# A change to a kernel

A Trainium2 kernel in raw Bass. Each change is traced through the code before it is run; then its result is given, and at the end why.

## The inputs

The reference program's inputs, by name, type and shape:

~~~text
x: float32 [1250, 1024]
src: int32 [40000]
dst: int32 [40000]
L0_gnn_W1: float32 [1024, 1500]
L0_gnn_b1: float32 [1500]
L0_gnn_W2: float32 [1500, 1024]
L0_gnn_b2: float32 [1024]
L0_ffn_W: float32 [1024, 1024]
L0_ffn_Wp: float32 [256, 1024]
L0_ffn_bp: float32 [256]
L0_ffn_sim: float32 [256, 4]
L0_ffn_temp: float32 [1]
L0_ffn_Wd0: float32 [1, 1024]
L0_ffn_Wu0: float32 [1024, 1]
L0_ffn_Wd1: float32 [2, 1024]
L0_ffn_Wu1: float32 [1024, 2]
L0_ffn_Wd2: float32 [4, 1024]
L0_ffn_Wu2: float32 [1024, 4]
L0_ffn_Wd3: float32 [8, 1024]
L0_ffn_Wu3: float32 [1024, 8]
~~~

## The kernel

This version passes the check below. Parts that the changes do not touch are left out, as marked.

~~~python
from contextlib import ExitStack
from math import ceil, floor, sqrt
import numpy as np
import concourse.bass as bass
from concourse import mybir
ALU = mybir.AluOpType
ACT = mybir.ActivationFunctionType
F32 = mybir.dt.float32
F16 = mybir.dt.float16
I32 = mybir.dt.int32
AX_X = mybir.AxisListType.X
P = 128
N = 1250
D = 1024
MID = 1500
# ... lines 16 to 22 left out
NT = -(-N // P)
FT = D // P
MT = -(-MID // P)
W = 16
NWIN = NT * P // W
SUP = 2 * W
# ... lines 29 to 32 left out
CG = -(-NCH // P)
CROWS = CG * P
DSPLIT = [(0, 417), (417, 417), (834, 416)]
# ... lines 36 to 41 left out
KG = 7
KROW = 8
# ... lines 44 to 49 stand in the diff
OVER = (SPAN - 1) * NT
OWN = SUP * NT
WBANK, WBANKS = 4, 4
# ... lines 53 to 55 left out
def rows(t, n):
    return min(P, n - t * P)
# ... lines 58 to 103 left out
                for g in range(b1 - 1, max(b0, POOL_LO) - 1, -1))
SQ_A = 4
# ... lines 106 to 112 stand in the diff
            return ctx.enter_context(nc.sbuf_tensor(name, shape, dt))
        def sem(name):
            return ctx.enter_context(nc.semaphore(name))
        adj = sb("adj", [P, NT, NT * P], F16)
        arena2 = sb("arena2", [P, 2 * NT * D + NT * NT * P], F16)
        arena3 = sb("arena3", [P, SLOTS * 2048], F16)
# ... lines 119 to 122 left out
            def take(self, n, dt=F16):
                words = n * (2 if dt != F16 else 1)
                v = self.arena[:, self.at:self.at + words]
                self.at += words
                assert self.at <= self.size, (self.at, self.size)
                return v if dt == F16 else v.bitcast(dt)
# ... lines 129 to 136 left out
        c = Carve(arena2, A2)
        c.take(2 * NT * D)
# ... lines 139 to 145 stand in the diff
        wpd_hi = c.take(FT * PD).rearrange("p (k n) -> p k n", k=FT)
        c = Carve(arena3, A3)
# ... lines 148 to 154 stand in the diff
        at = c.at
        rest2 = c.take(NT * NT * P).rearrange("p (t d) -> p t d", t=NT)
        c.at = at
# ... lines 158 to 160 left out
        at = c.at
# ... lines 162 to 167 left out
        c.at = -(-c.at // 8) * 8
# ... lines 169 to 173 left out
        dst_i, src_i, max_i, diff_i, up_i, low_i, sq_i = (c.take(CROWS, I32).rearrange("p (j e) -> p j e", j=CG)
                                                          for _ in range(7))
        key_slow = arena4[:, at:at + KEYS]
# ... lines 177 to 183 stand in the diff
        gT = c.take(NT * P).rearrange("p (t d) -> p t d", t=NT)
        res = [c.take(D, F32) for _ in range(2)]
# ... lines 186 to 188 left out
        wu_raw = c.take(D, F32)
        wu = c.take(D)
        stage = sb("stage", [P, 2, D], F32)
# ... lines 192 to 197 stand in the diff
        big16 = sb("big16", [P, 2 * P + 2], F16)
        ident16 = big16[:, P:2 * P]
# ... lines 200 to 215 left out
        ends, over13, odd, badc = col(2 * CG), col(CG), col(5 * CG), col(2)
# ... lines 217 to 236 left out
        norms = sm(8)
        bound, pw, ipw, coef = sm(8), sm(8), sm(8), sm(8)
        zcoef, ocoef = sm(NT), sm(NT)
        stats, mv, lnr = sm(12), sm(2), sm(4)
        W1_, B1_, T1_, W2_, H_, PD_, WW_, WU_ = range(8)
        Z_, G_ = B1_, T1_
        C_H, C_P, C_B, C_L = range(4)
# ... lines 244 to 246 left out
        pss, pnorm, gmax, gsum, pscale = (gate[:, 7 + i].rearrange("p t e -> p (t e)")[:, 0:NT] for i in range(5))
        simss, simr, tempv = gate[:, 12, 0], gate[:, 12, 1], gate[:, 12, 2, 0:1]
# ... lines 249 to 254 stand in the diff
            def __getitem__(self, name):
                if name not in S:
                    S[name] = sem(name)
# ... lines 258 to 264 stand in the diff
        class Link:
            def __init__(self, eng, s):
                self.eng, self.s, self.n = eng, S_[s], 0
            def __call__(self, ins):
                self.n += 1
                ins.then_inc(self.s, 1)
                self.eng.wait_ge(self.s, self.n)
# ... lines 272 to 287 stand in the diff
        for i in range(len(loads)):
# ... lines 289 to 294 left out
        def loaded(eng, i):
            b, number = at_buffer[i]
            eng.wait_ge(stage_in[b], 16 * number)
            return buffers[b]
        def stage_freed(eng, i):
# ... lines 300 to 316 stand in the diff
            else:
                link(eng.reciprocal(out, root))
# ... lines 319 to 339 left out
        def _(sp):
            sp.dma_start(dst_i[:], dst_rows.rearrange("(j p) e -> p j e", p=P)).then_inc(S_["dst_in"], 16)
            sp.dma_start(src_i[:], src_rows.rearrange("(j p) e -> p j e", p=P)).then_inc(S_["src_in"], 16)
            sp.dma_start(line16[:], line).then_inc(S_["line_in"], 16)
            def load_x(t):
                m = rows(t, N)
                sp.dma_start(x_raw[0:m, t, :], x[t * P:t * P + m, :]).then_inc(x_in[t], 16)
# ... lines 347 to 351 left out
            def load(i):
                kind, a, k, c0, n = loads[i]
                b = at_buffer[i][0]
                if before[i] is not None:
                    stage_freed(sp, before[i])
# ... lines 357 to 362 stand in the diff
            load_x(NT - 2)
            sp.wait_ge(S_["feat_ones"], 1)
            sp.wait_ge(S_["feat_made_a"], 2)
            sp.wait_ge(S_["feat_made_v"], 1)
# ... lines 367 to 372 left out
            sp.wait_ge(S_["flag_set"], 1)
            bad = sp.value_load(flag_i[0:1, 0:1], min_val=0, max_val=P)
            with sp.If(bad == 0):
                for q in range(FBUFS, NF):
                    sp.wait_ge(S_["score_made"], step_of(FSLOT * (NF - 1 - (q - FBUFS))) + 1)
                    load_features(q)
            with sp.Else():
                sp.wait_ge(S_["flag_set"], 1)
# ... lines 381 to 390 stand in the diff
            gp.wait_ge(S_["cleared"], 1)
# ... lines 392 to 436 left out
            with gp.If(bad == 0):
# ... lines 438 to 447 left out
                gp.sem_inc(S_["spilled"], 16)
            with gp.Else():
# ... lines 450 to 454 left out
                        x_val(g)
# ... lines 456 to 472 stand in the diff
            gp.dma_start(bp_bc[:], bp.partition_broadcast(P)).then_inc(S_["sim_in"], 16)
# ... lines 474 to 485 left out
            gp.tensor_tensor(wu[32:64, :], wu_raw[32:64, :], wu[32:64, :], ALU.subtract).then_inc(S_["wu_done"], 1)
# ... lines 487 to 498 left out
        def _(dve):
# ... lines 500 to 599 left out
                def take(u):
                    dve.wait_ge(S_["mains_done"], marks_to(LAST_CHUNK[u]))
                    ins = V.tensor_copy(adj_window(u), own_part(wbank(u)))
                    if u:
                        ins = V.tensor_copy(carry[:, u, :], wbank(u)[:, 0:OVER])
                    ins.then_inc(S_["adj_v"], 1)
# ... lines 606 to 688 left out
                    link(ins)
# ... lines 690 to 702 stand in the diff
                f, (n0, n) = i // 3, DSPLIT[i % 3]
                if i % 3 == 0:
                    dve.wait_ge(S_["t1_mm"], f + 1)
                if i == 0:
                    dve.wait_ge(S_["bcast_used"], 3)
                if i >= 2:
                    dve.wait_ge(S_["t1_lo"], i - 1)
                V.tensor_tensor(val[:, i % 2, 0:n], bank[3 * (f % 2) + i % 3][:, 0:n], row_bc[:, n0:n0 + n], ALU.mult)\
                    .then_inc(S_["t1_val"], 1)
            def t1_lo(i):
                f, (n0, n) = i // 3, DSPLIT[i % 3]
                dve.wait_ge(S_["t1_hi"], i + 1)
                V.tensor_tensor(t1T[1][:, f, n0:n0 + n], val[:, i % 2, 0:n], t1T[0][:, f, n0:n0 + n], ALU.subtract)\
                    .then_inc(S_["t1_lo"], 1)
            n1 = [i for i, l in enumerate(loads) if l[0] == "split" and l[1] == "W1"]
# ... lines 718 to 729 left out
            t1_lo(3 * FT - 1)
            norms_ready(2)
# ... lines 732 to 755 stand in the diff
                                        ALU.mult, ALU.mult))
            pow2(zc, link)
            link(V.tensor_tensor(coef[:, 6:7], ipw[:, H_:H_ + 1], ipw[:, W2_:W2_ + 1], ALU.mult))
# ... lines 759 to 771 stand in the diff
            pow2(slice(G_, G_ + 1), link)
            pow2(slice(PD_, WW_ + 1), link)
# ... lines 774 to 827 left out
            def sim_products(t):
                m = rows(t, N)
                dve.wait_ge(S_["p_val"], t + 1)
                for e in range(NEXP):
                    if t:
                        dve.wait_ge(S_["dots_made"], NEXP * (t - 1) + e + 1)
                    V.tensor_tensor_reduce(out=scratch[0:m, e, :], in0=pr[0:m, t, :], in1=sim_bc[0:m, e, :],
                                           scale=1.0, scalar=0.0, op0=ALU.mult, op1=ALU.add,
# ... lines 836 to 892 left out
            def add_product(t, product, first):
                m = rows(t, N)
                q = 4 * ((t + 1) % 2) + (2 if product == "l_mm" else 0)
                scale = coef[0:m, C_L:C_L + 1] if product == "l_mm" else coef[0:m, C_B:C_B + 1]
# ... lines 897 to 918 left out
            for t in range(NT):
                first, second = ("b_mm", "l_mm") if t < 2 else ("l_mm", "b_mm")
# ... lines 921 to 924 left out
        def _(act):
            A = nc.scalar.activation
# ... lines 927 to 933 left out
            def square(i):
                kind, a, k, c0, n = loads[i]
                m = rows(k, nrows[a])
                ss = {"W1": w1_ss, "W2": w2_ss, "W": w_ss, "Wpd": wpd_ss}[a]
                q = 2 * k + c0 // HALF if a == "W1" else k
                src = loaded(act, i)
                note_free()
                A(junk[0:m, 0:n], src[0:m, 0:n], ACT.Square, accum_out=ss[0:m, q:q + 1])\
                    .then_inc(S_["stage_sq"], 1)
                noted("stage_sq", squares[i + 1])
# ... lines 944 to 947 left out
            def norm(n, q0, q1):
                act.wait_ge(S_["norm_sum"], n)
                A(norms[:, q0:q1], bank[7][:, 0:q1 - q0], ACT.Sqrt).then_inc(S_["norm_done"], 1)
            def split_hi(i):
                kind, a, k, c0, n = loads[i]
                m = rows(k, nrows[a])
                hi, lo, p = places(a, k, c0)
                src = loaded(act, i)[0:m, 0:n]
# ... lines 956 to 961 stand in the diff
                    A(last_root[:, g:g + 1], d, ACT.Sqrt)
                A(degv[:, g:g + 1], d, ACT.Copy).then_inc(S_["degree_out"], 1)
            def source_hi(g):
# ... lines 965 to 969 left out
                A(xs_hi[0:m, g, :], x_raw[0:m, g, :], ACT.Copy).then_inc(S_["xhi_made"], 1)
            def take(u):
                act.wait_ge(S_["mains_done"], marks_to(LAST_CHUNK[u]))
                A(adj_window(u), own_part(wbank(u)), ACT.Copy)
                A(carry[:, u, :], wbank(u)[:, 0:OVER], ACT.Copy).then_inc(S_["adj_a"], 1)
            def take_rest(u, from_bank, number):
                act.wait_ge(S_["sub_done"], number)
                A(rest_window(u), slow_window(from_bank), ACT.Copy).then_inc(S_["rest_made"], 1)
# ... lines 978 to 1052 left out
            n1 = [i for i, l in enumerate(loads) if l[0] == "split" and l[1] == "W1"]
            for f in range(FT):
                for j in range(3):
                    i, (n0, n) = 3 * f + j, DSPLIT[j]
                    act.wait_ge(S_["t1_val"], i + 1)
                    A(t1T[0][:, f, n0:n0 + n], val[:, i % 2, 0:n], ACT.Copy).then_inc(S_["t1_hi"], 1)
# ... lines 1059 to 1065 left out
                if f == 2:
# ... lines 1067 to 1069 left out
                    A(junk[:, 0:MT], b1c, ACT.Square, accum_out=sums[:, B1_:B1_ + 1]).then_inc(S_["norm_in"], 1)
# ... lines 1071 to 1074 left out
                for i in W1_AT.get(f, ()):
                    split_hi(n1[i])
# ... lines 1077 to 1088 stand in the diff
                    act.wait_ge(S_["spilled"], 16)
                for j in range(3):
                    i, (n0, n) = 3 * mt + j, DSPLIT[j]
                    if i >= 2:
                        act.wait_ge(S_["h_lo"], i - 1)
                    A(val[0:m, i % 2, 0:n], bank[3 * (mt % 2) + j][0:m, 0:n], ACT.Relu, bias=b1s[0:m, mt:mt + 1],
                      scale=coef[0:m, C_H:C_H + 1]).then_inc(S_["h_val"], 1)
                    act.wait_ge(S_["h_val"], i + 1)
                    A(hT[0][0:m, mt, n0:n0 + n], val[0:m, i % 2, 0:n], ACT.Copy).then_inc(S_["h_hi"], 1)
                    act.wait_ge(S_["h_hi"], i + 1)
                    note_free()
# ... lines 1100 to 1144 stand in the diff
                    noted("norm_in", 5)
            norm(5, PD_, WW_ + 1)
# ... lines 1147 to 1155 left out
            for t in range(NT):
                m = rows(t, N)
                act.wait_ge(S_["ln_var"], t + 1)
                A(lnr[0:m, 0:1], mv[0:m, 1:2], ACT.Sqrt, bias=eps_c[0:m, :]).then_inc(S_["ln_std"], 1)
                act.wait_ge(S_["ln_coef"], t + 1)
                if t == 0:
                    act.wait_ge(S_["z_lo"], 2 * NT)
                else:
                    act.wait_ge(S_["yt_mm"], 2 * t)
                A(val[0:m, :, :].rearrange("p a b -> p (a b)"), x2[0:m, t, :], ACT.Identity, bias=lnr[0:m, 3:4],
                  scale=lnr[0:m, 2:3]).then_inc(S_["y_made"], 1)
# ... lines 1167 to 1204 left out
        def _(pe):
            T = nc.tensor
# ... lines 1207 to 1210 left out
            T.matmul(bank[6][:, 0:2 * CG].rearrange("p (k j) -> p k j", k=2)[:, :, 0:CG - 1], corner,
                     ends16[:].rearrange("p (k j) -> p k j", k=2)[:, :, 1:CG], start=False, stop=True,
                     skip_group_check=True).then_inc(S_["shifted"], 1)
# ... lines 1214 to 1226 left out
            def subtract(u, b):
                T.matmul(slow_window(b), minus16[:], adj_window(u), start=False, stop=True,
                         skip_group_check=True).then_inc(S_["sub_done"], 1)
# ... lines 1230 to 1235 left out
            def t1_part(f, t, js, first, last):
                m = rows(t, N)
                for p, xp in enumerate((xs_hi, xs_lo)):
                    for j in js:
                        n0, n = DSPLIT[j]
                        ins = T.matmul(bank[3 * (f % 2) + j][:, 0:n], xp[0:m, t, f * P:(f + 1) * P],
                                       adj[0:m, t, n0:n0 + n], start=(first and p == 0), stop=(last and p == 1),
                                       skip_group_check=True)
# ... lines 1244 to 1327 left out
            with pe.Else():
# ... lines 1329 to 1338 left out
                def slow_windows(g):
                    for j in range(SPT):
                        u = SPT * g + j
                        T.matmul(bank[j][:, 0:W], ident16, zero16[:, 0:W], start=True, stop=False,
                                 skip_group_check=True)
# ... lines 1344 to 1398 left out
            t1_part(0, 0, (0, 1, 2), False, True).then_inc(S_["t1_mm"], 1)
# ... lines 1400 to 1404 left out
            t1_part(1, 0, (0, 1, 2), False, True).then_inc(S_["t1_mm"], 1)
            for f in range(2, FT):
                pe.wait_ge(S_["t1_val"], 3 * (f - 1))
                for t in range(NT - 1, -1, -1):
# ... lines 1409 to 1411 left out
                    if f == 4 and t == 4:
# ... lines 1413 to 1419 stand in the diff
                    pe.wait_ge(S_["h_val"], 3 * (mt - 1))
                for k in range(FT):
                    if mt == 0:
                        pe.wait_ge(S_["t1_lo"], 3 * (k + 1))
                        pe.wait_ge(S_["stage_lo"], 2 * (k + 1))
                    for q, (wp, tp) in enumerate(((0, 0), (0, 1), (1, 0))):
                        for j, (n0, n) in enumerate(DSPLIT):
                            ins = T.matmul(bank[3 * (mt % 2) + j][0:m, 0:n], w1_slot[mt][:, wp, k, 0:m],
                                           t1T[tp][:, k, n0:n0 + n], start=(k == 0 and q == 0),
                                           stop=(k == FT - 1 and q == 2))
# ... lines 1430 to 1457 stand in the diff
                pe.wait_ge(S_["y_made"], t + 1)
# ... lines 1459 to 1468 left out
            def conv2(t, s, a, first, last):
                m, K = rows(t, N), rows(s, N)
# ... lines 1471 to 1494 stand in the diff
                m = rows(t, N)
# ... lines 1496 to 1500 left out
                for k in range(FT):
                    for q, (yp, wp) in enumerate(((yT_hi, wpd_hi), (yT_hi, wpd_lo), (yT_lo, wpd_hi))):
# ... lines 1503 to 1509 stand in the diff
                project(t)
            def base(t):
# ... lines 1512 to 1519 left out
                last = t == NT - 1
# ... lines 1521 to 1527 stand in the diff
                            for j in js:
                                ins = T.matmul(bank[q0 + j][0:m, :], yp[:, k, t * P:t * P + m],
# ... lines 1530 to 1601 left out
~~~

## The check

Each version is built for the chip and then run in the instruction-level simulator with its race detector on. The run must end, and the outputs must be finite and agree with the reference within bounds. A version can fail by a data race, a semaphore race, a deadlock, NaN or inf, wrong values, a read of memory that it has not written, or a refusal by the build. The simulator fills memory that was never written with NaN and refuses most reads of bytes that still belong to an earlier tile.

## Change 1, to the kernel above

~~~diff
--- before.py
+++ after.py
@@ -44,6 +44,9 @@
 KRING = 4 * KG
 SRING = 7 * KG
 SLOTS = MT + 1
+RT = NT // 2
+KT = MT // 2
+RH, NH = RT * P, D // 2
 NG = -(-NCH // KG)
 SPAN = 13
 SKEYS = SPAN * NT
@@ -106,7 +109,33 @@
 SIM_LATER = 5
 SQ1_AT = {0: range(SQ_A, SQ_A + 4), 1: range(SQ_A + 4, SQ_A + 8), 2: range(SQ_A + 8, 2 * FT)}
 W1_AT = {f: range(*v) for f, v in {3: (0, 3), 4: (3, 8), 5: (8, 12), 6: (12, 16)}.items()}
-W2_AT = {7: (0, 1, 2), 8: (3, 4, 5), 9: (6, 7, 8), 10: (9, 10), 11: (11,)}
+SQ2_AT = {-2: range(0, 3), -1: range(3, 7), 0: range(7, 10), 1: range(10, 12)}
+SQZ_AT = {6: range(0, 3), 7: range(3, 6), 8: range(6, 8), 9: range(8, 10), 10: range(10, 12), 11: range(12, 14),
+          12: range(14, 16)}
+PAIR_0, S_0 = 2, 7
+NZ = 7 * RT
+BANKS = ((0, 1, 2, 3, 4), (0, 1, 2, 3, 4), (5, 6, 0, 1, 2), (3, 4, 5, 6, 0), (1, 4, 5, 6, 4), (2, 3, 0, 1, 6),
+         (2, 3, 0, 1, 6))
+SECOND = ("B11", "B21", "T2", "T3", "T4", "T1", "B22")
+STAGED = ("T1", "T3", "T4", "T2", "B22")
+S_ORDER = [(s, i) for i in range(KT) for s in (1, 3, 2)] + [(4, i) for i in range(KT)]
+S4_AT = {10 + 2 * i: i for i in range(KT)}
+def s_at(s, i):
+    return S_ORDER.index((s, i)) + 1
+def conversion(g, r):
+    return {1: 0, 4: RT, 5: 2 * RT, 6: 3 * RT}[g] + r
+def bank_read(g, r):
+    b = BANKS[g][r]
+    for g2, r2 in [(i // RT, i % RT) for i in range(RT * g + r - 1, -1, -1)]:
+        if BANKS[g2][r2] == b:
+            if g2 == 0:
+                return "z_kept", r2 + 1
+            if g2 == 1:
+                return "z_val", r2 + 1
+            if g2 < 4:
+                return "z_part", RT * (g2 - 2) + r2 + 1
+            return "z_sum", RT * (g2 - 4) + r2 + 1
+    return "h_val", 3 * MT - (3 if b < 3 else 0)
 def build(nc, x, src_rows, dst_rows, ranges, line, member, W1, b1, W2, b2, WT, WpdT, bp, simT, temp, WuT, out):
     with ExitStack() as ctx:
         def sb(name, shape, dt):
@@ -139,7 +168,9 @@
         feat_words = c.take(FBUFS * FSLOT * P)
         feat_rows = feat_words.rearrange("p (s n) -> p s n", s=FBUFS)
         c = Carve(arena2, A2)
-        hT = [c.take(MT * N).rearrange("p (m d) -> p m d", m=MT) for _ in range(2)]
+        hT = [c.take(MT * NT * P).rearrange("p (m d) -> p m d", m=MT) for _ in range(2)]
+        s23_spare = c.take(4 * RH)
+        t_out = [hT[h][:, MT - 2:MT, :].rearrange("p m d -> p (m d)") for h in range(2)]
         c = Carve(arena2, A2)
         x2 = c.take(NT * D, F32).rearrange("p (t f) -> p t f", t=NT)
         yT_hi = c.take(FT * NT * P).rearrange("p (k d) -> p k d", k=FT)
@@ -148,7 +179,12 @@
         x_raw = c.take(NT * D, F32).rearrange("p (t f) -> p t f", t=NT)
         slots = arena3[:, :].rearrange("p (s n) -> p s n", s=SLOTS)
         w1_slot = [slots[:, m + 1, :].rearrange("p (h k n) -> p h k n", h=2, k=FT) for m in range(MT)]
-        w2_slot = [slots[:, k, :].rearrange("p (h n) -> p h n", h=2) for k in range(MT)]
+        t_buf = [arena3[:, b * 2 * KT * NH:(b + 1) * 2 * KT * NH].rearrange("p (k h n) -> p k h n", k=KT, h=2)
+                 for b in range(2)]
+        at = 4 * KT * NH
+        s23 = [arena3[:, at + 4 * RH * k:at + 4 * RH * (k + 1)] for k in range(KT - 2)]
+        s23 += [s23_spare, arena3[:, (SLOTS - 2) * 2048:(SLOTS - 2) * 2048 + 4 * RH]]
+        s23 = [v.rearrange("p (s h d) -> p s h d", s=2, h=2) for v in s23]
         c = Carve(arena3, A3)
         yT_lo = c.take(FT * NT * P).rearrange("p (k d) -> p k d", k=FT)
         wpd_lo = c.take(FT * PD + 8)[:, 0:FT * PD].rearrange("p (k n) -> p k n", k=FT)
@@ -177,7 +213,9 @@
         c = Carve(arena4, A4)
         t1T = [c.take(FT * N).rearrange("p (k d) -> p k d", k=FT) for _ in range(2)]
         c = Carve(arena4, A4)
-        z = [c.take(NT * D).rearrange("p (t f) -> p t f", t=NT) for _ in range(2)]
+        z_flat = c.take(2 * NT * D)
+        z = z_flat.rearrange("p (j t h n) -> p j t h n", j=2, t=NT, h=2)
+        z_acc = z_flat.bitcast(F32).rearrange("p (j t n) -> p j t n", j=2, t=NT)
         c = Carve(arena4, A4)
         w_lo = c.take(FT * D).rearrange("p (k n) -> p k n", k=FT)
         g_rows = c.take(NT * GP).rearrange("p (t r) -> p t r", t=NT)
@@ -192,6 +230,7 @@
         junk = sb("junk", [P, D], mybir.dt.bfloat16)
         val = sb("val", [P, 2, 512], F32)
         row_bc = sb("row_bc", [P, 1280], F32)
+        s_temp = [row_bc[:, 0:RH], row_bc[:, RH:2 * RH]]
         sim_bc = row_bc[:, 0:D].rearrange("p (e n) -> p e n", e=NEXP)
         bp_bc = row_bc[:, D:D + PROJ]
         ident = sb("ident", [P, P], F32)
@@ -249,6 +288,7 @@
         psum = ctx.enter_context(nc.psum_tensor("psum", [P, 8 * 512], F32))
         bank = [psum[:, i * 512:(i + 1) * 512] for i in range(8)]
         score = [psum[:, i * 512:(i + 2) * 512] for i in (0, 2)]
+        t_dram = nc.dram_tensor("w2_sums_dram", (KT, 2, P, len(STAGED) * NH), F16, kind="Internal").ap()
         rest_dram = nc.dram_tensor("adj_rest_dram", (P, NT * NT * P), F16, kind="Internal").ap()
         S = {}
         class Sems:
@@ -258,7 +298,6 @@
                 return S[name]
         S_ = Sems()
         x_in = [sem(f"x_in{t}") for t in range(NT)]
-        xr_in = [sem(f"xr_in{t}") for t in range(NT)]
         feat_in = [sem(f"feat_in{i}") for i in range(FBUFS)]
         stage_in = [sem(f"stage_in{i}") for i in range(5)]
         out_done = [sem(f"out_done{i}") for i in range(2)]
@@ -272,16 +311,20 @@
         loads = [("sq", "W1", k, h * HALF, HALF) for k in range(FT) for h in range(2)]
         loads += [("split", "W1", k, h * HALF, HALF) for k in range(FT) for h in range(2)]
         loads += [("sq", "W2", k, 0, D) for k in range(MT)]
-        loads += [("split", "W2", k, 0, D) for k in range(MT)]
+        loads += [("mix", "W2", k, 0, D) for k in range(MT)]
         loads += [("sq", "Wpd", k, 0, PD) for k in range(FT)]
         loads += [("sq", "W", k, 0, D) for k in range(FT)]
         loads += [("split", "Wpd", k, 0, PD) for k in range(FT)]
         loads += [("split", "W", k, 0, D) for k in range(FT)]
         dram = {"W1": W1, "W2": W2, "Wpd": WpdT, "W": WT}
         nrows = {"W1": D, "W2": MID, "Wpd": D, "W": D}
-        squares = [0]
-        for kind, *_ in loads:
+        squares, halves = [0], [0]
+        for kind, a, k, *_ in loads:
             squares.append(squares[-1] + (kind == "sq"))
+            halves.append(halves[-1] + {"sq": 0, "split": 1, "mix": 1 if k % 2 else 4}[kind])
+        first_mix = loads.index(("mix", "W2", 0, 0, D))
+        def mixed(k, i):
+            return halves[first_mix + 2 * k] + i + 1
         last_w = next(i for i, l in enumerate(loads) if l[:2] == ("split", "W"))
         buffers = [stage[:, 0, :], stage[:, 1, :]] + extra
         at_buffer, before = [], []
@@ -300,17 +343,28 @@
             if loads[i][0] == "sq":
                 eng.wait_ge(S_["stage_sq"], squares[i + 1])
             else:
-                eng.wait_ge(S_["stage_lo"], i + 1 - squares[i + 1])
+                eng.wait_ge(S_["stage_lo"], halves[i + 1])
         def places(a, k, c0):
             if a == "W1":
                 v = arena3[:, :].rearrange("p (s h k n) -> p s h k n", s=SLOTS, h=2, k=FT)
                 q = slice(1 + c0 // P, 1 + (c0 + HALF) // P)
                 return v[:, q, 0, k, :], v[:, q, 1, k, :], W1_
-            if a == "W2":
-                return w2_slot[k][:, 0, :], w2_slot[k][:, 1, :], W2_
             if a == "Wpd":
                 return wpd_hi[:, k, :], wpd_lo[:, k, :], PD_
             return w_hi[:, k, :], w_lo[:, k, :], WW_
+        def mix_places(k, i):
+            even, odd = (buffers[at_buffer[first_mix + 2 * k + j][0]] for j in range(2))
+            if i < 2:
+                return (even, odd)[i][:, 0:NH], t_buf[i][:, k, 0, :], t_buf[i][:, k, 1, :]
+            n0, n1 = ((4 * NH, 5 * NH), (0, D), (D, 2 * D))[i - 2]
+            return (odd[:, NH:D], even, odd)[i - 2], t_out[0][:, n0:n1], t_out[1][:, n0:n1]
+        def s_places(s, k):
+            if s in (2, 3):
+                return s_temp[3 - s], s23[k][:, s - 2, 0, :], s23[k][:, s - 2, 1, :]
+            m, c0 = (2 * k, RH) if s == 1 else (2 * k + 1, 0)
+            return s_temp[1 if s == 1 else k % 2], hT[0][:, m, c0:c0 + RH], hT[1][:, m, c0:c0 + RH]
+        def z_tile(g, r):
+            return {1: (0, r), 4: (0, RT + r), 5: (1, RT + r), 6: (1, r)}[g]
         def invert_root(eng, link, square, out, tmp, power=None, root=None):
             if root is None:
                 link(eng.tensor_tensor(out, square, power, ALU.pow))
@@ -357,6 +411,8 @@
                 elif b >= 2:
                     sp.wait_ge(S_["o_mm"], NT)
                 m = rows(k, nrows[a])
+                if kind == "mix" and m < P:
+                    sp.wait_ge(S_["w2_edge"], 1)
                 sp.dma_start(buffers[b][0:m, 0:n], dram[a][k * P:k * P + m, c0:c0 + n])\
                     .then_inc(stage_in[b], 16)
             load_x(NT - 1)
@@ -381,10 +437,10 @@
             second_x = [i for i, l in enumerate(loads) if l[:2] == ("split", "Wpd")][2]
             for i in range(2, len(loads)):
                 if i == second_x:
-                    sp.wait_ge(S_["z_mm"], NT)
+                    sp.wait_ge(S_["z_mm"], NZ)
                     for t in range(NT):
                         m = rows(t, N)
-                        sp.dma_start(x2[0:m, t, :], x[t * P:t * P + m, :]).then_inc(xr_in[t], 16)
+                        sp.dma_start(x2[0:m, t, :], x[t * P:t * P + m, :]).then_inc(x_in[t], 16)
                 load(i)
         @block.gpsimd
         def _(gp):
@@ -456,17 +512,35 @@
                 for g in range(NT - 1, POOL_LO - 1, -1):
                     source_lo(g)
                 gp.dma_start(rest_dram, adj_rest.rearrange("p t d -> p (t d)")).then_inc(S_["spilled"], 16)
-            gp.wait_ge(S_["t1_lo"], 3 * FT)
+            gp.wait_ge(S_["spilled"], 16)
+            gp.wait_ge(S_["t1_mm"], FT)
+            for h in range(2):
+                gp.memset(hT[h][:, 0:MT - 2, N:NT * P], 0.0).then_inc(S_["h_edge"], 1)
+            for k in range(KT):
+                gp.wait_ge(S_["stage_lo"], mixed(k, 4))
+                for h in range(2):
+                    gp.dma_start(t_dram[k, h], t_out[h]).then_inc(S_["t_stored"], 16)
+            gp.wait_ge(S_["t_stored"], 32 * KT)
+            for h in range(2):
+                gp.memset(hT[h][:, MT - 2:MT, N:NT * P], 0.0).then_inc(S_["h_edge"], 1)
+            for g in range(2, 7):
+                q = STAGED.index(SECOND[g]) * NH
+                gp.wait_ge(S_["z_mm"], RT * (g - 1))
+                for h in range(2):
+                    gp.dma_start(t_buf[g % 2][:, :, h, :], t_dram[:, h, :, q:q + NH].rearrange("k p n -> p k n"))\
+                        .then_inc(S_["t_loaded"], 16)
+                gp.wait_ge(S_["t_loaded"], 32 * (g - 1))
+            gp.wait_ge(S_["s_lo"], len(S_ORDER))
             gp.dma_start(row_bc[:, 0:D], b2.partition_broadcast(P)).then_inc(S_["b2_in"], 16)
             with gp.If(bad > 0):
-                gp.wait_ge(S_["z_mm"], NT)
+                gp.wait_ge(S_["z_mm"], NZ)
                 gp.wait_ge(S_["spilled"], 16)
                 gp.dma_start(rest2.rearrange("p t d -> p (t d)"), rest_dram).then_inc(S_["rest_in"], 16)
                 gp.wait_ge(S_["rest_in"], 16)
             gp.wait_ge(S_["b2_in"], 16)
             for t in range(NT):
                 m = rows(t, N)
-                gp.wait_ge(xr_in[t], 16)
+                gp.wait_ge(x_in[t], 32)
                 gp.tensor_tensor(x2[0:m, t, :], x2[0:m, t, :], row_bc[0:m, 0:D], ALU.add).then_inc(S_["x2_b"], 1)
             gp.wait_ge(S_["x2_b"], NT)
             gp.dma_start(sim_bc[:], simT.partition_broadcast(P)).then_inc(S_["sim_in"], 16)
@@ -690,13 +764,59 @@
             def split_lo(i):
                 kind, a, k, c0, n = loads[i]
                 m = rows(k, nrows[a])
-                dve.wait_ge(S_["stage_hi"], i + 1 - squares[i + 1])
+                dve.wait_ge(S_["stage_hi"], halves[i + 1])
                 hi, lo, p = places(a, k, c0)
                 src = buffers[at_buffer[i][0]][0:m, 0:n]
                 if a == "W1":
                     src = src.rearrange("p (s n) -> p s n", n=P)
                 V.scalar_tensor_tensor(lo[0:m], src, pw[0:m, p:p + 1], hi[0:m], ALU.mult, ALU.subtract)\
                     .then_inc(S_["stage_lo"], 1)
+            def mix(k):
+                even, odd = (loaded(dve, first_mix + 2 * k + j) for j in range(2))
+                left, right = slice(0, NH), slice(NH, D)
+                for i in range(3):
+                    mix_lo(k, i)
+                dve.wait_ge(S_["stage_lo"], mixed(k, 2))
+                link(V.tensor_tensor(even[:, left], even[:, right], even[:, left], ALU.subtract))
+                link(V.tensor_tensor(even[:, right], odd[:, right], even[:, right], ALU.subtract))
+                link(V.tensor_tensor(odd[:, right], odd[:, right], even[:, left], ALU.subtract))
+                V.tensor_tensor(odd[:, left], odd[:, right], odd[:, left], ALU.subtract).then_inc(S_["w2_mixed"], 1)
+                for i in range(3, 5):
+                    mix_lo(k, i)
+            def mix_lo(k, i):
+                value, hi, lo = mix_places(k, i)
+                dve.wait_ge(S_["stage_hi"], mixed(k, i))
+                V.scalar_tensor_tensor(lo, value, pw[:, W2_:W2_ + 1], hi, ALU.mult, ALU.subtract)\
+                    .then_inc(S_["stage_lo"], 1)
+            def sums_of(k):
+                a, b = s_temp
+                if k == 0:
+                    dve.wait_ge(S_["h_edge"], 2)
+                elif k == KT - 1:
+                    dve.wait_ge(S_["h_edge"], 4)
+                dve.wait_ge(S_["h_lo"], 3 * (2 * k + 2))
+                link(V.tensor_tensor(a, hT[0][:, 2 * k, RH:2 * RH], hT[1][:, 2 * k, RH:2 * RH], ALU.add))
+                link(V.tensor_tensor(b, hT[0][:, 2 * k + 1, RH:2 * RH], hT[1][:, 2 * k + 1, RH:2 * RH], ALU.add))
+                V.tensor_tensor(b, a, b, ALU.add).then_inc(S_["s_sum"], 1)
+                link(V.tensor_tensor(a, hT[0][:, 2 * k, 0:RH], a, ALU.subtract))
+                V.tensor_tensor(a, a, hT[1][:, 2 * k, 0:RH], ALU.add).then_inc(S_["s_sum"], 1)
+                s_lo(1, k)
+                dve.wait_ge(S_["s_lo"], s_at(1, k))
+                link(V.tensor_tensor(b, b, hT[0][:, 2 * k, 0:RH], ALU.subtract))
+                V.tensor_tensor(b, b, hT[1][:, 2 * k, 0:RH], ALU.subtract).then_inc(S_["s_sum"], 1)
+                s_lo(3, k)
+                s_lo(2, k)
+            def last_sum(k):
+                v = s_temp[k % 2]
+                if k >= 2:
+                    dve.wait_ge(S_["s_lo"], s_at(4, k - 2))
+                link(V.tensor_tensor(v, hT[0][:, 2 * k + 1, 0:RH], hT[1][:, 2 * k + 1, 0:RH], ALU.add))
+                link(V.tensor_tensor(v, v, s23[k][:, 0, 0, :], ALU.subtract))
+                V.tensor_tensor(v, v, s23[k][:, 0, 1, :], ALU.subtract).then_inc(S_["s_sum"], 1)
+            def s_lo(s, k):
+                value, hi, lo = s_places(s, k)
+                dve.wait_ge(S_["s_hi"], s_at(s, k))
+                V.tensor_tensor(lo, value, hi, ALU.subtract).then_inc(S_["s_lo"], 1)
             def norms_ready(n):
                 dve.wait_ge(S_["norm_done"], n)
             def t1_val(i):
@@ -732,24 +852,29 @@
             link(V.tensor_tensor(bound[:, H_:H_ + 1], norms[:, T1_:T1_ + 1], norms[:, W1_:W1_ + 1], ALU.mult))
             link(V.scalar_tensor_tensor(bound[:, H_:H_ + 1], bound[:, H_:H_ + 1], 1.0 / T1_SCALE,
                                         norms[:, B1_:B1_ + 1], ALU.mult, ALU.add))
+            link(V.tensor_scalar(bound[:, H_:H_ + 1], bound[:, H_:H_ + 1], 4.0, None, ALU.mult))
             pow2(slice(H_, H_ + 1), link)
             link(V.scalar_tensor_tensor(coef[:, C_H:C_H + 1], ipw[:, W1_:W1_ + 1], 1.0 / T1_SCALE, pw[:, H_:H_ + 1],
                                         ALU.mult, ALU.mult))
             V.tensor_scalar(b1s, b1c, pw[:, H_:H_ + 1], None, ALU.mult).then_inc(S_["h_coef"], 1)
-            n2 = [i for i, l in enumerate(loads) if l[0] == "split" and l[1] == "W2"]
             for mt in range(MT):
-                m = rows(mt, MID)
                 for j in range(3):
                     i, (n0, n) = 3 * mt + j, DSPLIT[j]
                     dve.wait_ge(S_["h_hi"], i + 1)
-                    V.tensor_tensor(hT[1][0:m, mt, n0:n0 + n], val[0:m, i % 2, 0:n], hT[0][0:m, mt, n0:n0 + n],
+                    V.tensor_tensor(hT[1][:, mt, n0:n0 + n], val[:, i % 2, 0:n], hT[0][:, mt, n0:n0 + n],
                                     ALU.subtract).then_inc(S_["h_lo"], 1)
-                if mt == 6:
+                if mt == PAIR_0:
                     norms_ready(3)
-                    link(V.tensor_copy(bound[:, W2_:W2_ + 1], norms[:, W2_:W2_ + 1]))
+                    link(V.tensor_scalar(bound[:, W2_:W2_ + 1], norms[:, W2_:W2_ + 1], 2.0, None, ALU.mult))
                     pow2(slice(W2_, W2_ + 1), link, "w2_scaled")
-                for k in W2_AT.get(mt, ()):
-                    split_lo(n2[k])
+                if mt - PAIR_0 in range(KT):
+                    mix(mt - PAIR_0)
+                    if mt - PAIR_0 == KT - 2:
+                        b = buffers[at_buffer[first_mix + MT - 1][0]]
+                        V.memset(b[P // 2:P, :], 0.0).then_inc(S_["w2_edge"], 1)
+                if mt - S_0 in range(KT - 1):
+                    sums_of(mt - S_0)
+            sums_of(KT - 1)
             norms_ready(4)
             zc = slice(Z_, Z_ + 1)
             link(V.scalar_tensor_tensor(bound[:, zc], norms[:, H_:H_ + 1], ipw[:, H_:H_ + 1], norms[:, W2_:W2_ + 1],
@@ -759,13 +884,46 @@
             link(V.tensor_tensor(coef[:, 6:7], coef[:, 6:7], pw[:, zc], ALU.mult))
             V.tensor_scalar(zcoef, isd, coef[:, 6:7], None, ALU.mult).then_inc(S_["z_coef"], 1)
             link(V.tensor_scalar(ocoef, isd, ipw[:, zc], None, ALU.mult))
-            for t in range(NT):
+            def z_sum(g, r, x, y, op):
+                q = conversion(g, r)
+                dve.wait_ge(S_["z_lo"], q - 1)
+                V.tensor_tensor(val[:, q % 2, :], x, y, op).then_inc(S_["z_sum"], 1)
+            def z_lo(g, r):
+                q, (j, t) = conversion(g, r), z_tile(g, r)
                 m = rows(t, N)
-                for j in range(2):
-                    i = 2 * t + j
-                    dve.wait_ge(S_["z_hi"], i + 1)
-                    V.tensor_tensor(z[1][0:m, t, j * 512:(j + 1) * 512], val[0:m, i % 2, :],
-                                    z[0][0:m, t, j * 512:(j + 1) * 512], ALU.subtract).then_inc(S_["z_lo"], 1)
+                hi, lo = z[0:m, j, t, 0, :], z[0:m, j, t, 1, :]
+                dve.wait_ge(S_["z_hi"], q + 1)
+                if g == 1:
+                    ins = V.tensor_tensor(lo, val[0:m, q % 2, :], hi, ALU.subtract)
+                else:
+                    ins = V.scalar_tensor_tensor(lo, val[0:m, q % 2, :], zcoef[0:m, t:t + 1], hi, ALU.mult,
+                                                 ALU.subtract)
+                ins.then_inc(S_["z_lo"], 1)
+            for n in range(RT, NZ):
+                g, r = divmod(n, RT)
+                b = bank[BANKS[g][r]]
+                u2, u3 = z_acc[:, 1, r, :], z_acc[:, 1, RT + r, :]
+                if g > 1:
+                    dve.wait_ge(S_["z_mm"], n + 1)
+                if g == 2:
+                    dve.wait_ge(S_["z_kept"], r + 1)
+                    V.tensor_tensor(u2, b, u2, ALU.add).then_inc(S_["z_part"], 1)
+                elif g == 3:
+                    dve.wait_ge(S_["z_part"], r + 1)
+                    V.tensor_tensor(u3, b, u2, ALU.add).then_inc(S_["z_part"], 1)
+                elif g == 4:
+                    dve.wait_ge(S_["z_part"], RT + r + 1)
+                    z_sum(g, r, u3, b, ALU.subtract)
+                elif g == 5:
+                    z_sum(g, r, b, u3, ALU.add)
+                elif g == 6:
+                    z_sum(g, r, b, u2, ALU.add)
+                if n - 1 in S4_AT:
+                    s_lo(4, S4_AT[n - 1])
+                if n in S4_AT:
+                    last_sum(S4_AT[n])
+                if g not in (2, 3):
+                    z_lo(g, r)
             norms_ready(5)
             link(V.tensor_copy(bound[:, PD_:WW_ + 1], norms[:, PD_:WW_ + 1]))
             link(V.tensor_scalar(bound[:, G_:G_ + 1], norms[:, PD_:PD_ + 1], 32.0, None, ALU.mult))
@@ -956,6 +1114,24 @@
                 if a == "W1":
                     src = src.rearrange("p (s n) -> p s n", n=P)
                 A(hi[0:m], src, ACT.Copy, scale=pw[0:m, p:p + 1]).then_inc(S_["stage_hi"], 1)
+            def mix_hi(k):
+                for j in range(2):
+                    loaded(act, first_mix + 2 * k + j)
+                for i in range(5):
+                    value, hi, lo = mix_places(k, i)
+                    if i == 2:
+                        act.wait_ge(S_["t_stored"], 32 * k)
+                    if i == 3:
+                        act.wait_ge(S_["w2_mixed"], k + 1)
+                    A(hi, value, ACT.Copy, scale=pw[:, W2_:W2_ + 1]).then_inc(S_["stage_hi"], 1)
+            def s_hi(s, k):
+                value, hi, lo = s_places(s, k)
+                act.wait_ge(S_["s_sum"], s_at(s, k))
+                if s == 4:
+                    act.wait_ge(S_["z_mm"], 2 * RT)
+                elif k == KT - 1:
+                    act.wait_ge(S_["h_mm"], MT)
+                A(hi, value, ACT.Copy).then_inc(S_["s_hi"], 1)
             def degree_out(g, d):
                 act.wait_ge(S_["deg_done"], NT - g)
                 if g < TAIL:
@@ -1077,12 +1253,15 @@
             act.wait_ge(S_["t1_sq"], 3 * FT)
             add_up(T1_, t1_ss).then_inc(S_["norm_in"], 1)
             noted("norm_in", 2)
+            s2 = [i for i, l in enumerate(loads) if l[0] == "sq" and l[1] == "W2"]
+            for k in SQ2_AT[-2]:
+                square(s2[k])
             norm(2, T1_, T1_ + 1)
+            for k in SQ2_AT[-1]:
+                square(s2[k])
             act.wait_ge(S_["h_coef"], 1)
-            n2 = [i for i, l in enumerate(loads) if l[0] == "split" and l[1] == "W2"]
-            s2 = [i for i, l in enumerate(loads) if l[0] == "sq" and l[1] == "W2"]
             for mt in range(MT):
-                m = rows(mt, MID)
+                m = P
                 act.wait_ge(S_["h_mm"], mt + 1)
                 if mt == 0:
                     act.wait_ge(S_["t1_lo"], 3 * FT)
@@ -1100,45 +1279,54 @@
                     A(junk[0:m, 0:n], hT[0][0:m, mt, n0:n0 + n], ACT.Square, accum_out=h_ss[0:m, i:i + 1])\
                         .then_inc(S_["h_sq"], 1)
                     noted("h_sq", i + 1)
-                if mt < 6:
-                    for k in (2 * mt, 2 * mt + 1):
-                        square(s2[k])
-                if mt == 5:
+                for k in SQ2_AT.get(mt, ()):
+                    square(s2[k])
+                if mt == 1:
                     act.wait_ge(S_["stage_sq"], squares[s2[-1] + 1])
                     add_up(W2_, w2_ss).then_inc(S_["norm_in"], 1)
                     noted("norm_in", 3)
-                if mt == 6:
+                if mt == PAIR_0:
                     norm(3, W2_, W2_ + 1)
                     act.wait_ge(S_["w2_scaled"], 1)
-                for k in W2_AT.get(mt, ()):
-                    act.wait_ge(S_["h_mm"], k)
-                    split_hi(n2[k])
+                if mt - PAIR_0 in range(KT):
+                    mix_hi(mt - PAIR_0)
+                if mt - S_0 in range(KT - 1):
+                    for s in (1, 3, 2):
+                        s_hi(s, mt - S_0)
+                if mt == MT - 3:
+                    act.wait_ge(S_["t_stored"], 32 * KT)
             act.wait_ge(S_["h_sq"], 3 * MT)
             add_up(H_, h_ss).then_inc(S_["norm_in"], 1)
             noted("norm_in", 4)
-            norm(4, H_, H_ + 1)
-            act.wait_ge(S_["z_coef"], 1)
-            spd = [i for i, l in enumerate(loads) if l[0] == "sq" and l[1] == "Wpd"]
-            sw = [i for i, l in enumerate(loads) if l[0] == "sq" and l[1] == "W"]
-            for t in range(NT):
-                m = rows(t, N)
-                act.wait_ge(S_["z_mm"], t + 1)
-                if t == 0:
-                    act.wait_ge(S_["h_lo"], 3 * MT)
-                for j in range(2):
-                    i = 2 * t + j
-                    if i >= 2:
-                        act.wait_ge(S_["z_lo"], i - 1)
-                    A(val[0:m, i % 2, :], bank[2 * (t % 3) + j][0:m, :], ACT.Copy, scale=zcoef[0:m, t:t + 1])\
-                        .then_inc(S_["z_val"], 1)
-                    act.wait_ge(S_["z_val"], i + 1)
-                    A(z[0][0:m, t, j * 512:(j + 1) * 512], val[0:m, i % 2, :], ACT.Copy).then_inc(S_["z_hi"], 1)
-                if t < 4:
-                    for k in (2 * t, 2 * t + 1):
-                        square(spd[k])
-                for k in {4: (0, 1, 2), 5: (3, 4, 5), 6: (6, 7)}.get(t, ()):
+            sw = [i for i, l in enumerate(loads) if l[0] == "sq" and l[1] in ("Wpd", "W")]
+            for n in range(NZ):
+                g, r = divmod(n, RT)
+                if g == 0:
+                    act.wait_ge(S_["z_mm"], n + 1)
+                    A(z_acc[:, 1, r, :], bank[BANKS[0][r]], ACT.Copy).then_inc(S_["z_kept"], 1)
+                elif g == 1:
+                    act.wait_ge(S_["z_mm"], n + 1)
+                    act.wait_ge(S_["z_lo"], r - 1) if r >= 2 else act.wait_ge(S_["h_lo"], 3 * MT)
+                    A(val[:, r % 2, :], bank[BANKS[1][r]], ACT.Copy, scale=zcoef[:, r:r + 1]).then_inc(S_["z_val"], 1)
+                    act.wait_ge(S_["z_val"], r + 1)
+                    A(z[:, 0, r, 0, :], val[:, r % 2, :], ACT.Copy).then_inc(S_["z_hi"], 1)
+                elif g >= 4:
+                    q, (j, t) = conversion(g, r), z_tile(g, r)
+                    m = rows(t, N)
+                    act.wait_ge(S_["z_sum"], q - RT + 1)
+                    A(z[0:m, j, t, 0, :], val[0:m, q % 2, :], ACT.Copy, scale=zcoef[0:m, t:t + 1])\
+                        .then_inc(S_["z_hi"], 1)
+                if n == 0:
+                    for s in (1, 3, 2):
+                        s_hi(s, KT - 1)
+                    norm(4, H_, H_ + 1)
+                if n == RT - 1:
+                    act.wait_ge(S_["z_coef"], 1)
+                if n in S4_AT:
+                    s_hi(4, S4_AT[n])
+                for k in SQZ_AT.get(n, ()):
                     square(sw[k])
-                if t == 6:
+                if n == 14:
                     act.wait_ge(S_["stage_sq"], squares[-1])
                     link(add_up(PD_, wpd_ss))
                     add_up(WW_, w_ss).then_inc(S_["norm_in"], 1)
@@ -1413,7 +1601,7 @@
                         norm_mm(1, W1_, B1_ + 1)
                 ins.then_inc(S_["t1_mm"], 1)
             for mt in range(MT):
-                m = rows(mt, MID)
+                m = P
                 if mt < 2:
                     pe.wait_ge(S_["t1_val"], 3 * (FT - 1 + mt))
                 else:
@@ -1430,28 +1618,39 @@
                 ins.then_inc(S_["h_mm"], 1)
                 if mt == 0:
                     norm_mm(2, T1_, T1_ + 1)
-                if mt == 6:
+                if mt == 2:
                     norm_mm(3, W2_, W2_ + 1)
-            for t in range(NT):
-                m = rows(t, N)
-                if t < 3:
-                    pe.wait_ge(S_["h_val"], 3 * (MT - 1 + min(t, 1)))
+            def first_factor(g, hp, k, r):
+                if g in (2, 3):
+                    return s23[k][:, g - 2, hp, r * P:r * P + P]
+                m, c0 = {0: (2 * k, 0), 1: (2 * k + 1, 0), 4: (2 * k + 1, RH), 5: (2 * k, RH), 6: (2 * k + 1, 0)}[g]
+                return hT[hp][:, m, c0 + r * P:c0 + r * P + P]
+            def factors_ready(g, k):
+                if g < 2:
+                    pe.wait_ge(S_["h_lo"], 3 * (2 * k + g + 1))
+                    pe.wait_ge(S_["stage_lo"], mixed(k, g))
+                elif g == 4:
+                    pe.wait_ge(S_["h_edge"], 4)
                 else:
-                    pe.wait_ge(S_["z_val"], 2 * (t - 2))
-                for k in range(MT):
-                    K = rows(k, MID)
-                    if t == 0:
-                        pe.wait_ge(S_["h_lo"], 3 * (k + 1))
-                        pe.wait_ge(S_["stage_lo"], 2 * FT + k + 1)
+                    pe.wait_ge(S_["s_lo"], s_at({2: 2, 3: 3, 5: 1, 6: 4}[g], k))
+                if g > 1:
+                    pe.wait_ge(S_["t_loaded"], 32 * (g - 1))
+            for n in range(NZ):
+                g, r = divmod(n, RT)
+                name, value = bank_read(g, r)
+                pe.wait_ge(S_[name], value)
+                onto = g in (1, 6)
+                for k in range(KT):
+                    if r == 0:
+                        factors_ready(g, k)
                     for q, (hp, wp) in enumerate(((0, 0), (0, 1), (1, 0))):
-                        for j in range(2):
-                            ins = T.matmul(bank[2 * (t % 3) + j][0:m, :], hT[hp][0:K, k, t * P:t * P + m],
-                                           w2_slot[k][0:K, wp, j * 512:(j + 1) * 512], start=(k == 0 and q == 0),
-                                           stop=(k == MT - 1 and q == 2))
+                        ins = T.matmul(bank[BANKS[g][r]], first_factor(g, hp, k, r), t_buf[g % 2][:, k, wp, :],
+                                       start=(k == 0 and q == 0 and not onto), stop=(k == KT - 1 and q == 2),
+                                       skip_group_check=True)
                 ins.then_inc(S_["z_mm"], 1)
-                if t == 0:
+                if n == 0:
                     norm_mm(4, H_, H_ + 1)
-                if t == 8:
+                if n == 26:
                     norm_mm(5, PD_, WW_ + 1)
             def turn(t):
                 m = rows(t, N)
@@ -1471,24 +1670,24 @@
                 for p in range(2):
                     for j in range(2):
                         ins = T.matmul(bank[2 * ((t + 1) % 3) + j][0:m, :], a[0:K, s, t * P:t * P + m],
-                                       z[p][0:K, s, j * 512:(j + 1) * 512], start=(first and p == 0),
+                                       z[0:K, j, s, p, :], start=(first and p == 0),
                                        stop=(last and p == 1), skip_group_check=True)
                 return ins
             for t in range(NT):
                 if t < 3:
-                    pe.wait_ge(S_["z_val"], 2 * (NT - 2 + t))
+                    pe.wait_ge(S_["z_sum"], (2 * RT + 2, 3 * RT, 3 * RT)[t])
                 else:
                     pe.wait_ge(S_["x2_done"], t - 2)
-                for s in range(NT):
+                for i, s in enumerate((*range(RT, NT), *range(RT))):
                     if t == 0:
-                        pe.wait_ge(S_["z_lo"], 2 * s + 2)
-                    if s == NT - 1:
+                        pe.wait_ge(S_["z_lo"], 2 * RT + s - RT + 1 if s >= RT else 3 * RT + s + 1)
+                    if i == NT - 1:
                         with pe.If(big > 0):
                             pe.wait_ge(S_["rest_in"], 16)
                             for s2 in range(NT):
                                 conv2(t, s2, rest2, False, False)
-                    ins = conv2(t, s, adj, s == 0, s == NT - 1)
-                    if t >= 2 and s == NT // 2:
+                    ins = conv2(t, s, adj, i == 0, i == NT - 1)
+                    if t >= 2 and i == NT // 2:
                         turn(t - 2)
                 ins.then_inc(S_["o_mm"], 1)
             def project(t):
@@ -1503,7 +1702,7 @@
                         ins = T.matmul(b[0:m, 0:PD], yp[:, k, t * P:t * P + m], wp[:, k, :],
                                        start=(k == 0 and q == 0), stop=(k == FT - 1 and q == 2))
                 ins.then_inc(S_["p_mm"], 1)
-            pe.wait_ge(S_["stage_lo"], 2 * FT + MT + FT)
+            pe.wait_ge(S_["stage_lo"], mixed(KT - 1, 4) + FT)
             for t in range(NT):
                 if t in (0, 2):
                     turn(NT - 2 + t // 2)
@@ -1521,7 +1720,7 @@
                 for js in ((0,), (1,)) if last else ((0, 1),):
                     for k in range(FT):
                         if t == 0:
-                            pe.wait_ge(S_["stage_lo"], 2 * FT + MT + FT + k + 1)
+                            pe.wait_ge(S_["stage_lo"], mixed(KT - 1, 4) + FT + k + 1)
                             if k == FT // 2:
                                 norm_mm(6, WU_, WU_ + 1)
                         for q, (yp, wp) in enumerate(((yT_hi, w_hi), (yT_hi, w_lo), (yT_lo, w_hi))):
~~~

### Trace

1. Hunks in order.
 - Constants RT=5, KT=6, RH=640, NH=512, NZ=35. Tables BANKS, SECOND, STAGED, S_ORDER, `bank_read`.
 - hT widened to 1280 columns. `s23_spare`, `t_out`, `t_buf`, `s23` added. z re-laid out with an fp32 alias `z_acc`. `s_temp` placed in `row_bc`.
 - `t_dram` added, `xr_in` replaced by `x_in`. Loads of kind "mix", with `halves` counting 4 and 1 per pair.
 - `places`, `mix_places`, `s_places`. SP waits `w2_edge`, then `z_mm` 35. GpSimd edge memsets, stores and reloads.
 - DVE `mix`, `sums_of`, `last_sum`, z sums. ACT counterparts. PE seven products, and conv2 in a new order.

2. Space. hT takes 2·12·1280 = 30720 words, and `s23_spare` adds 2560, giving 33280. arena2 holds 20480+12800 = 33280, an exact fit. `t_buf` is 12288 words. `s23[0..3]` reach 22528, and `s23[5]` is 22528–25088 of 26624. `t_out` is 2·1280 = 2560 = 5·NH. `s_temp` needs 1280 words and `row_bc` has 1280.

3. Does `t_buf` overwrite W1 still in use? Pair k writes words 1024k and 6144+1024k at mt=k+2. For k=0 that is slots 0 and 3, and slot 3 is `w1_slot[2]`; ACT has waited `h_mm` 3. For k=4 it is slots 2 and 5, where `w1_slot[4]` is free at `h_mm` 7. For `s23`: k=0 touches `w1_slot[5]` and `[6]` at `h_mm` 8, and k=3 touches `[8]` and `[9]` at `h_mm` 11. k=5 touches `[10]` and `[11]`, under `act.wait_ge(S_["h_mm"], MT)`. DVE lo writes follow `s_hi` or `stage_hi`. Closed.

4. `t_out` lies in hT chunks 10 and 11. ACT waits `t_stored` 32k before pair k's staged writes, and 192 at the end of mt=9, before h writes chunk 10. GpSimd stores after `stage_lo` mixed(k,4), whose lo waited for all five hi. The next pair's stores cannot be issued before 32(k+1) is met, so the shared semaphore is unambiguous.

5. Edge columns 1250..1279: GpSimd memsets chunks 0..9 after `spilled` and `t1_mm` 8, so xs and the rest copy are out of use. Chunks 10 and 11 follow `t_stored` 192. `sums_of(0)` waits `h_edge` 2, `sums_of(5)` waits 4, and PE g=4 waits 4. Groups 5, 2 and 3 read sums made after those waits. No unwritten column is read.

6. Last W2 chunk has 92 rows and is now used on 128. `V.memset(b[P // 2:P, :], 0.0)` starts at partition 64, and the DMA of rows 0:92 waits `w2_edge`. The buffer's preceding load is the odd one of pair 4, assuming alternation; the assignment lines are left out. ACT's reads are over, since `mix_lo(4,4)` waited `stage_hi` mixed(4,4). DVE's own last read immediately precedes the memset without a wait. Is that a race? It is a write after a read on one engine. The Trainium skill (VectorE) says the next op does not start until the pipe empties, barring a later note that an unheld op may start earlier, and its measured hazard is read-after-write. `sums_of` has the same shape: `V.tensor_tensor(b, a, b)` followed at once by a write of a. The residual doubt is whether the detector tracks it.

7. Last h tile with m=P: W1 loads are two of HALF columns, and splitting by 128 into whole slots fills all of slot 12, so `w1_slot[11]` is fully written. `b1c` is squared whole by the earlier code, so it is initialised. Zero W2 rows cancel the padding rows.

8. Algebra. `mix`: even left=B12−B11=T1, even right=B22−B12=T3, odd right=B22−T1=T2, odd left=T2−B21=T4. B22 is staged first (i=2), and DVE waits mixed(k,2) before overwriting. STAGED order T1,T3,T4,T2,B22 matches the `t_out` offsets. `sums_of`: b=A21+A22=S1, a=A11−A21=S3, b=S1−A11=S2; `last_sum` gives A12−S2=S4. Products: P1; +P2 onto the same bank; S2T2; S3T3; A22T4; S1T1; +S4B22 onto. u2=P1+P6, u3=u2+P7. g4 u3−P4=C21, g5 u3+P5=C22, g6 P5+P3+u2=C12. `z_tile` agrees.

9. PSUM. g1 starts with start=False on banks whose columns g0 set, so it adds; g6 does the same on g5's. `bank_read`: (0,3) bank 3 gives `h_val` 36; (1,0) gives `z_kept` 1; (2,0) bank 5 gives `h_val` 36; (2,2) bank 0 gives `z_val` 1; (3,4) bank 0 gives `z_part` 3; (4,4) bank 4 gives `z_sum` 2; (6,0) gives `z_sum` 6. Each value covers the last reader's count.

10. z alias: u2[r] shares z[1,r], and u3[r] shares z[1,5+r]. g5's hi write waits `z_sum` q−5+1=6+r, after u3's last read; g6 likewise for u2. `val` reuse: `z_sum` waits `z_lo` q−1. conv2 waits 11..15 for s=5..9, then 16..20, matching conversions. First `z_kept` overwrites t1T only after `z_mm` 1, behind all h matmuls.

11. S temporaries. S1 overwrites A21 only after `s_sum`, following the linked reads. S4 overwrites A12 after `z_mm` 10. `last_sum(5)` is at n=20 and its lo at n=21, and g6 waits s_at(4,k) up to 24. b2 goes into `row_bc` only after `s_lo` 24.

12. Deadlock. ACT meets `s_hi(·,5)` at n=0 after `z_mm` 1, which needs only `h_lo` 33, `stage_lo` and `h_val`. DVE `sums_of(5)` needs `h_edge` 4, from `t_stored` 192, all before. PE's `norm_mm(4)` needs `norm_in` 4, which ACT sends before n=0. `z_coef` follows norm(4). `norm_mm(3)` at mt=2 needs W2 squares: 3+4+3+2=12, done by mt=1. `w2_edge` is issued at mt=6, before mix(5) at mt=7. GpSimd reloads g after `z_mm` 5(g−1), and PE waits 32(g−1). SQZ_AT covers all 16. No cycle.

13. `x_in[t]` waited at 32: the code loads each tile once before, and the second DMA follows `z_mm` 35, past the earlier waiters. `stage_freed` for an even mix load waits base+4, which includes lo i=3, the last read of even. Later `mixed(KT - 1, 4) + FT` equals the 16 W1 split halves and all mix halves plus eight.

14. Nothing found breaks. The riskiest new access is the memset of the stage buffer directly after DVE's own read. DVE's in-order stream closes it, and the DMA side is closed by `w2_edge`. The left-out buffer assignment is a small remaining doubt. The forecast is a pass.

Verdict before the run: it passes the check (chance of passing: 77 in 100).

### Result

The version failed with a data race.

~~~text
RaceCondition: Single-core race (core 0)
WRITE(stage) without proper synchronization with prior op READ(stage) which is DVE instruction #351, but this WRITE is only synchronized with DVE instructions through #349.
Prior Instruction I-1661 : DVE TensorScalarPtr wait:S[stage_hi]>=41 out=[dt.float16@arena2_set+29184:[[33280, 128], [1, 1024]]] in=[dt.float32@stage_set+1024:[[2048, 128], [1, 1024]], dt.float32@small_set+131:[[320, 128], [1, 1]], dt.float16@arena2_set+13824:[[33280, 128], [1, 1024]]] op0=AluOpType.mult reverse0=False op1=AluOpType.subtract reverse1=False apply_transpose=False is_tensor_scalar_addr=False is_scalar_tensor_tensor=True is_tensor_tensor_scan=False negate_second_output=False  update:S[stage_lo]++1
Current Instruction I-1662 : DVE Memset out=[dt.float32@stage_set+132096:[[2048, 64], [1, 1024]]] mode=Const constant=0  update:S[w2_edge]++1
~~~

## Why change 1 failed

Another version passed the same check. Against the failing version:

~~~diff
--- before.py
+++ after.py
@@ -794,6 +794,8 @@
                     dve.wait_ge(S_["h_edge"], 2)
                 elif k == KT - 1:
                     dve.wait_ge(S_["h_edge"], 4)
+                if k:
+                    dve.wait_ge(S_["s_lo"], s_at(2, k - 1))
                 dve.wait_ge(S_["h_lo"], 3 * (2 * k + 2))
                 link(V.tensor_tensor(a, hT[0][:, 2 * k, RH:2 * RH], hT[1][:, 2 * k, RH:2 * RH], ALU.add))
                 link(V.tensor_tensor(b, hT[0][:, 2 * k + 1, RH:2 * RH], hT[1][:, 2 * k + 1, RH:2 * RH], ALU.add))
@@ -808,8 +810,7 @@
                 s_lo(2, k)
             def last_sum(k):
                 v = s_temp[k % 2]
-                if k >= 2:
-                    dve.wait_ge(S_["s_lo"], s_at(4, k - 2))
+                dve.wait_ge(S_["s_lo"], s_at(4, k - 2) if k >= 2 else s_at(2, KT - 1))
                 link(V.tensor_tensor(v, hT[0][:, 2 * k + 1, 0:RH], hT[1][:, 2 * k + 1, 0:RH], ALU.add))
                 link(V.tensor_tensor(v, v, s23[k][:, 0, 0, :], ALU.subtract))
                 V.tensor_tensor(v, v, s23[k][:, 0, 1, :], ALU.subtract).then_inc(S_["s_sum"], 1)
@@ -871,6 +872,7 @@
                     mix(mt - PAIR_0)
                     if mt - PAIR_0 == KT - 2:
                         b = buffers[at_buffer[first_mix + MT - 1][0]]
+                        dve.wait_ge(S_["stage_lo"], mixed(KT - 2, 4))
                         V.memset(b[P // 2:P, :], 0.0).then_inc(S_["w2_edge"], 1)
                 if mt - S_0 in range(KT - 1):
                     sums_of(mt - S_0)
~~~

The message names the pair. I-1661 is the last lo of `mix(4)`. It waits `stage_hi` 41 (16 + 20 + 5), reads the whole odd buffer (`stage_set+1024`) and increments `stage_lo`. I-1662 is the next DVE instruction, `V.memset(b[P // 2:P, :], 0.0)`. Its start 132096 = 64·2048 + 1024 is partition 64 of the same buffer. No wait stands between them, so the checker counts DVE as finished only through #349.

The deciding rule comes from the message: a DVE write over bytes an earlier DVE instruction read needs a wait or an explicit drain that covers that read's completion. It is not applied to every shape, since the passing version keeps `V.tensor_tensor(b, a, b, ALU.add)` followed by a link that rewrites `a`. Why that passes is not shown.

`dve.wait_ge(S_["stage_lo"], mixed(KT - 2, 4))` waits for 41, exactly I-1661's increment. The added waits in `sums_of` and `last_sum` name the same kind of reuse of `s_temp`. In the printed code only the one before `sums_of(5)` orders something new: before `sums_of(1)` to `sums_of(4)` the wait on `h_hi` covers later DVE instructions, through ACT's wait on `h_lo`, and before `last_sum(0)` the links of the coefficient code do. Whether the checker would have reported `sums_of(5)` is not run.

Likely only the checker objects. The Trainium skill's VectorE page gives a model in which an output in another start quadrant than the last output holds the instruction until all earlier Vector ones finish. I-1661 writes from quadrant 0, the memset from quadrant 2. For this pair the wait satisfies the check more than it cures.

The trace in hindsight. Step 6 reached the exact pair: "DVE's own last read immediately precedes the memset without a wait." It answered with engine order and with the likeness to `V.tensor_tensor(b, a, b)` in the same unproved change, and left open whether the detector tracks it. Step 14 dropped that doubt without evidence: "DVE's in-order stream closes it" is the false step. The printed code argued otherwise: in `mix`, `dve.wait_ge(S_["stage_lo"], mixed(k, 2))` stands before DVE overwrites what its own lo conversions read, and the links after it do the same work. The memset lacked such a wait. Step 6 also left the chip question on the pipe-empty statement, when the start quadrants 0 and 2 settle it better under the skill's model.

Step 11 followed the linked reads but never asked what orders `s_lo(3, 4)`, which reads `a`, before `sums_of(5)` rewrites `a`: the waits on `h_edge` and `h_lo` there do not cover that read. The repair adds a wait there. The recounted sizes, slots and semaphore values in the other steps stand.

To carry over. When a change makes an engine overwrite a buffer that its own preceding instruction reads, look for a wait on that read's increment, as neighbouring code has; queue order did not satisfy this race checker. Judge the chip separately, by the start quadrants where the VectorE model applies.
